# A change to a kernel

A Trainium2 kernel in Tile for eight cores. Each change is traced through the code before it is run; then its result is given, and at the end why.

## The inputs

From the reference program:

~~~python
kernel_name = 'mk_seq_postln_d2_jaxref_r8_9a316b'
~~~

The reference program's inputs, by name, type and shape, before any split over the cores:

~~~text
L0_attn_x: bfloat16 [16, 256, 128]
L0_attn_q_w: bfloat16 [16, 64, 128]
L0_attn_q_b: bfloat16 [16, 1, 64]
L0_attn_k_w: bfloat16 [16, 64, 128]
L0_attn_k_b: bfloat16 [16, 1, 64]
L0_attn_v_w: bfloat16 [16, 64, 128]
L0_attn_v_b: bfloat16 [16, 1, 64]
L0_attn_l_w: bfloat16 [128, 1024]
L0_attn_l_b: bfloat16 [1, 128]
L0_ffn_gate_w: bfloat16 [64, 128]
L0_ffn_gate_bias: bfloat16 [64]
L0_ffn_Wg: bfloat16 [64, 88, 128]
L0_ffn_Wu: bfloat16 [64, 88, 128]
L0_ffn_Wd: bfloat16 [64, 128, 88]
L0_ffn_Sg: bfloat16 [176, 128]
L0_ffn_Su: bfloat16 [176, 128]
L0_ffn_Sd: bfloat16 [128, 176]
L1_attn_wq: bfloat16 [128, 128]
L1_attn_bq: bfloat16 [128]
L1_attn_wk: bfloat16 [128, 128]
L1_attn_bk: bfloat16 [128]
L1_attn_wv: bfloat16 [128, 128]
L1_attn_bv: bfloat16 [128]
L1_attn_wo: bfloat16 [128, 128]
L1_attn_bo: bfloat16 [128]
L1_attn_rot_cos: bfloat16 [512, 4]
L1_attn_rot_sin: bfloat16 [512, 4]
L1_ffn_CB: bfloat16 [128, 128]
L1_ffn_SCB: bfloat16 [128]
L1_ffn_bias: bfloat16 [128]
~~~

## The kernel

This version passes the check below.

~~~python
import contextlib
import numpy as np
import ml_dtypes
import concourse.bass as bass
from concourse import mybir
BF = mybir.dt.bfloat16
F32 = mybir.dt.float32
AF = mybir.ActivationFunctionType
OP = mybir.AluOpType
AX = mybir.AxisListType
def input_shard_spec():
    return {"L0_attn_x": (("core_a", "core_b", "hbm"), None, None)}
def _consts():
    ident = np.eye(128, dtype=np.float32)
    sel = np.zeros((128, 4, 128), np.float32)
    for eg in range(4):
        for p in range(128):
            sel[eg * 16 + p // 8, eg, p] = 1.0
    p = np.arange(128)
    kmask = np.zeros((128, 64), np.float32)
    kmask[:] = (((p % 32) // 8)[:, None] == (np.arange(64) // 16)[None, :])
    vmask = np.zeros((128, 32), np.float32)
    vmask[:] = (((p % 64) // 16)[:, None] == (np.arange(32) // 8)[None, :])
    rep8 = (np.arange(128)[None, :] % 8 == p[:, None]).astype(np.float32)
    hsel = ((p % 32)[:, None] == ((p % 64) // 16)[None, :]).astype(np.float32)
    cen = np.eye(128, dtype=np.float32) - 1.0 / 128.0
    return np.concatenate([ident, sel.reshape(128, 512), kmask, vmask, rep8, cen, hsel], axis=1)
def kernel(tc, ins, outs):
    nc = tc.nc
    out = outs[0]
    PE, DVE, ACT, POOL, SP = nc.tensor, nc.vector, nc.scalar, nc.gpsimd, nc.sync
    cst_d = nc.inline_tensor(_consts().astype(ml_dtypes.bfloat16), name="cst_bf")
    id32_d = nc.inline_tensor(np.eye(128, dtype=np.float32), name="cst_id32")
    with (
        tc.sbuf_pool(name="w", bufs=1) as W,
        tc.sbuf_pool(name="work", bufs=2) as S,
        tc.psum_pool(name="ps", bufs=4) as PS,
        tc.psum_pool(name="pm", bufs=2) as PM,
        tc.psum_pool(name="pacc", bufs=2) as PA,
        contextlib.ExitStack() as stack,
        tc.manual_schedule(),
    ):
        def wt(shape, name, d=BF):
            return W.tile(shape, d, name=name)
        def mm(name="mm", d=F32):
            return PM.tile([128, 2048 // (4 if d == F32 else 2)], d, name=name, tag="mm")
        def sb(name="s"):
            return PS.tile([128, 512], F32, name=name, tag="s")
        x_d = ins["L0_attn_x"]
        xT = wt([128, 512], "xT")
        wkT = wt([128, 1024], "wkT")
        wqT = wt([128, 1024], "wqT")
        wvT = wt([128, 1024], "wvT")
        kb = wt([128, 8], "kb")
        vb = wt([128, 1024], "vb")
        cst = wt([128, 128 + 512 + 64 + 32 + 128 + 128 + 128], "cst")
        ident = cst[:, 0:128]
        sel = cst[:, 128:640].rearrange("p (g q) -> p g q", g=4)
        kmask = cst[:, 640:704]
        vmask = cst[:, 704:736]
        rep8 = cst[:, 736:864]
        cen = cst[:, 864:992]
        hsel = cst[:, 992:1120]
        id32 = wt([128, 128], "id32", F32)
        xtok = wt([128, 4, 128], "xtok")
        def hpd(k):
            return ins[k][:, :, :].rearrange("h p d -> (h p) d")
        def bload(eng, key, n, name, pool=None):
            t = (pool or wt)([128, n], name)
            eng.dma_start(out=t[:], in_=ins[key][:, :].flatten().partition_broadcast(128)
                          if len(ins[key].shape) == 2 else ins[key][:].partition_broadcast(128))
            return t
        wdn = [wt([128, 16, 88], f"wdn{g}") for g in range(4)]
        lwT = wt([128, 8, 128], "lwT")
        gwT = wt([128, 64], "gwT")
        sgT = wt([128, 176], "sgT")
        suT = wt([128, 176], "suT")
        wgT = [wt([128, 128, 11], f"wgT{g}") for g in range(4)]
        wuT = [wt([128, 128, 11], f"wuT{g}") for g in range(4)]
        sdn = wt([128, 176], "sdn")
        def load_wdn(g):
            SP.dma_start(out=wdn[g][:], in_=ins["L0_ffn_Wd"][g * 16:(g + 1) * 16].rearrange("e h i -> h e i"))
        idb = wt([128, 128], "idb")
        ACT.dma_start(
            out=xtok[:].rearrange("p (b i) d -> p b (i d)", b=2),
            in_=x_d[:, :, :].rearrange("b (p i) d -> p b (i d)", i=2))
        ACT.dma_start(out=idb[:], in_=cst_d[:, 0:128])
        POOL.dma_start(out=kb[:], in_=ins["L0_attn_k_b"][:, :, :].flatten().rearrange("(a q) -> q a", q=128))
        mhalf = wt([128, 2], "mhalf", F32)
        POOL.memset(mhalf[:], -0.5)
        SP.dma_start_transpose(wkT[:], hpd("L0_attn_k_w"))
        SP.dma_start_transpose(wqT[:], hpd("L0_attn_q_w"))
        SP.dma_start_transpose(wvT[:], hpd("L0_attn_v_w"))
        SP.dma_start(out=vb[:], in_=ins["L0_attn_v_b"][:, :, :].flatten().partition_broadcast(128))
        lb = bload(POOL, "L0_attn_l_b", 128, "lb")
        POOL.dma_start(out=id32[:], in_=id32_d[:, :])
        gb = bload(POOL, "L0_ffn_gate_bias", 64, "gb")
        SP.dma_start(out=cst[:], in_=cst_d[:, :])
        load_wdn(0)
        SP.dma_start_transpose(lwT[:], ins["L0_attn_l_w"][:, :])
        SP.dma_start_transpose(gwT[:], ins["L0_ffn_gate_w"][:, :])
        SP.dma_start_transpose(sgT[:], ins["L0_ffn_Sg"][:, :])
        SP.dma_start_transpose(suT[:], ins["L0_ffn_Su"][:, :])
        SP.dma_start(out=sdn[:], in_=ins["L0_ffn_Sd"][:, :])
        for g in range(4):
            SP.dma_start_transpose(wgT[g][:].rearrange("d p a -> d (p a)"),
                                   ins["L0_ffn_Wg"][g * 16:(g + 1) * 16].rearrange("e i d -> (e i) d"))
            SP.dma_start_transpose(wuT[g][:].rearrange("d p a -> d (p a)"),
                                   ins["L0_ffn_Wu"][g * 16:(g + 1) * 16].rearrange("e i d -> (e i) d"))
            if g < 3:
                load_wdn(g + 1)
        sq = {}
        for k in ("wk", "wq", "wv", "wo"):
            sq[k] = wt([128, 128], k + "T1")
            SP.dma_start_transpose(sq[k][:], ins["L1_attn_" + k][:, :])
        cbT0 = wt([128, 128], "cbT0")
        SP.dma_start_transpose(cbT0[:], ins["L1_ffn_CB"][:, :])
        for b in range(2):
            xp = mm("xp", BF)
            for i in range(2):
                PE.transpose(xp[:, i * 128:(i + 1) * 128], xtok[:, 2 * b + i, :], idb[:])
            DVE.tensor_copy(xT[:, b * 256:(b + 1) * 256].rearrange("d (p i) -> d i p", i=2),
                            xp[:, :256].rearrange("d (i p) -> d i p", i=2))
        gbh = wt([128, 64], "gbh", F32)
        POOL.tensor_scalar(gbh[:], gb[:], 0.5, None, op0=OP.add)
        xr = wt([128, 4, 128], "xr", F32)
        POOL.tensor_tensor(xr[:], xtok[:], lb[:].unsqueeze(1).to_broadcast([128, 4, 128]), op=OP.add)
        dmy = wt([128, 1], "dmy", F32)
        wdT = [wt([128, 11, 128], f"wdT{g}") for g in range(4)]
        sdT = wt([128, 2, 128], "sdT")
        def prep_wd(k):
            tp = mm("wdp", BF)
            if k == 6:
                for s in range(2):
                    PE.transpose(tp[:88, s * 128:(s + 1) * 128], sdn[:, s * 88:(s + 1) * 88], ident)
                DVE.tensor_copy(sdT[:88].rearrange("p s h -> p (s h)"), tp[:88, :256])
                return
            idx = list(range(k * 8, min(k * 8 + 8, 44)))
            for n, t in enumerate(idx):
                g, a = divmod(t, 11)
                PE.transpose(tp[:, n * 128:(n + 1) * 128],
                             wdn[g][:].rearrange("h e i -> h (e i)")[:, a:1408:11], ident)
            n0 = 0
            while n0 < len(idx):
                g, a = divmod(idx[n0], 11)
                n1 = n0
                while n1 < len(idx) and idx[n1] // 11 == g:
                    n1 += 1
                DVE.tensor_copy(wdT[g][:, a:a + n1 - n0, :],
                                tp[:, n0 * 128:n1 * 128].rearrange("p (a h) -> p a h", h=128))
                n0 = n1
        P1 = {}
        def load_l1():
            P1["bo"] = bload(SP, "L1_attn_bo", 128, "bo")
            P1["scb"] = bload(SP, "L1_ffn_SCB", 128, "scb")
            P1["fb"] = bload(SP, "L1_ffn_bias", 128, "fb")
            P1["bocol"] = wt([128, 1], "bocol")
            SP.dma_start(out=P1["bocol"][:], in_=ins["L1_attn_bo"][:].unsqueeze(1))
            P1["won"] = wt([128, 128], "won")
            SP.dma_start(out=P1["won"][:], in_=ins["L1_attn_wo"][:, :])
            bvr = P1["bvr"] = wt([128, 64], "bvr")
            r8 = P1["r8"] = wt([8, 34], "r8")
            SP.dma_start(out=r8[:, 0:16], in_=ins["L1_attn_bq"][:].rearrange("(c d) -> d c", d=8))
            SP.dma_start(out=r8[:, 16:32], in_=ins["L1_attn_bk"][:].rearrange("(c d) -> d c", d=8))
            for two in range(2):
                SP.dma_start(out=r8[two:8:2, 32:33], in_=ins["L1_attn_rot_cos"][256].unsqueeze(1))
                SP.dma_start(out=r8[two:8:2, 33:34], in_=ins["L1_attn_rot_sin"][256].unsqueeze(1))
            for half in range(2):
                SP.dma_start(
                    out=bvr[half * 64:(half + 1) * 64, :].rearrange("p (j d) -> p j d", d=8),
                    in_=ins["L1_attn_bv"][:].rearrange("(j c d) -> c j d", c=2, d=8)[half].partition_broadcast(64))
            csd = P1["csd"] = wt([128, 8], "csd")
            SP.dma_start(out=csd[:, 0:4], in_=ins["L1_attn_rot_cos"][256].partition_broadcast(128))
            SP.dma_start(out=csd[:, 4:8], in_=ins["L1_attn_rot_sin"][256].partition_broadcast(128))
        load_l1()
        wks = wt([128, 16, 4, 8], "wks")
        wqs = wt([128, 16, 4, 8], "wqs")
        MB = wt([128, 16, 64], "MB")
        cbT = wt([128, 128], "cbT")
        W2 = wt([128, 128], "W2")
        WO2 = wt([128, 128], "WO2")
        eps = wt([128, 1], "eps", F32)
        POOL.memset(eps[:], 1e-5)
        r8s = wt([128, 34], "r8s", F32)
        bqr = r8s[:, 0:16]
        def prep_l1():
            sq2 = wt([128, 8], "sq2", F32)
            csd = P1["csd"]
            POOL.tensor_tensor(sq2[:], csd[:], csd[:], op=OP.mult)
            c2 = wt([128, 4], "c2", F32)
            POOL.tensor_tensor(c2[:], sq2[:, 0:4], sq2[:, 4:8], op=OP.add)
            kscale = wt([128, 4], "kscale", F32)
            POOL.tensor_scalar(kscale[:], c2[:], float(1.0 / np.sqrt(8.0)), None, op0=OP.mult)
            wk_sc = wt([128, 128], "wk_sc")
            POOL.tensor_tensor(
                wk_sc[:].rearrange("m (c k two) -> m c k two", c=16, two=2),
                sq["wk"][:].rearrange("m (c k two) -> m c k two", c=16, two=2),
                kscale[:].unsqueeze(1).unsqueeze(3).to_broadcast([128, 16, 4, 2]), op=OP.mult)
            POOL.tensor_copy(wks[:], wk_sc[:].rearrange("m (c d) -> m c d", d=8).unsqueeze(2).to_broadcast([128, 16, 4, 8]))
            POOL.tensor_copy(wqs[:], sq["wq"][:].rearrange("m (c d) -> m c d", d=8).unsqueeze(2).to_broadcast([128, 16, 4, 8]))
            r8p = mm("r8p")
            PE.matmul(r8p[:, :34], rep8[:8], P1["r8"][:], start=True, stop=True)
            DVE.tensor_copy(r8s[:], r8p[:, :34])
            cq2 = wt([128, 2], "cq2", F32)
            POOL.tensor_tensor(cq2[:], r8s[:, 32:34], r8s[:, 32:34], op=OP.mult)
            krow = wt([128, 1], "krow", F32)
            POOL.tensor_tensor(krow[:], cq2[:, 0:1], cq2[:, 1:2], op=OP.add)
            bks = wt([128, 16], "bks", F32)
            POOL.tensor_scalar(bks[:], r8s[:, 16:32], krow[:], float(1.0 / np.sqrt(8.0)), op0=OP.mult, op1=OP.mult)
            POOL.tensor_tensor(MB[:], kmask.unsqueeze(1).to_broadcast([128, 16, 64]),
                               bks[:].unsqueeze(2).to_broadcast([128, 16, 64]), op=OP.mult)
            sc127 = wt([128, 128], "sc127", F32)
            POOL.tensor_scalar(sc127[:], P1["scb"][:], 1.0 / 127.0, None, op0=OP.mult)
            POOL.tensor_tensor(cbT[:], cbT0[:], sc127[:], op=OP.mult)
        def prep_w2():
            wp = mm("wp")
            PE.matmul(wp[:, :128], cen, cbT[:], start=True, stop=False)
            PE.matmul(wp[:, :128], cen, ident, start=False, stop=True)
            ACT.activation(W2[:], wp[:, :128], AF.Copy)
            wp2 = mm("wp2")
            PE.matmul(wp2[:, :128], P1["won"][:], W2[:], start=True, stop=True)
            ACT.activation(WO2[:], wp2[:, :128], AF.Copy)
        def layernorm(zp, res, y):
            z = S.tile([128, 2, 128], F32, name="z")
            DVE.tensor_tensor(z[:], zp, res, op=OP.add)
            st = S.tile([128, 2, 6], F32, name="st")
            mv = S.tile([128, 2, 2], F32, name="mv")
            for i in range(2):
                DVE.bn_stats(st[:, i, :], z[:, i, :])
            for i in range(2):
                DVE.bn_aggr(mv[:, i, :], st[:, i, :])
            ve = S.tile([128, 2], F32, name="ve")
            POOL.tensor_scalar(ve[:], mv[:, :, 1], 1e-5, None, op0=OP.add)
            rs = S.tile([128, 2], F32, name="rs")
            POOL.tensor_tensor(rs[:], ve[:], mhalf[:], op=OP.pow)
            for i in range(2):
                DVE.tensor_scalar(y[:, i, :], z[:, i, :], mv[:, i, 0:1], rs[:, i:i + 1],
                                  op0=OP.subtract, op1=OP.mult)
        every = wt([128, 2, 8, 256], "every")
        mine = wt([128, 2, 256], "mine")
        ccs = []
        col = contextlib.ExitStack()
        def enter_collective():
            ccs.append(col.enter_context(
                tc.collective(replica_groups=[list(range(8))], shared_outs=[every[:]], sems=2)))
        DEN_LO, DEN_HI = 1.0e-15, 1.0e25
        N_OK = 128 * 576
        ok = wt([128, 576], "ok")
        den0s = wt([128, 64], "den0s", F32)
        ones = wt([128, 1], "ones")
        POOL.memset(ones[:], 1.0)
        total = wt([1, 1], "total", F32)
        total_i = wt([1, 1], "total_i", mybir.dt.int32)
        def in_range(eng, flag, v, lo, hi):
            n = flag.shape[1]
            le = S.tile([128, n], BF, name=f"le{n}")
            eng.tensor_scalar(le[:], v, hi, None, op0=OP.is_le)
            if eng is DVE:
                DVE.scalar_tensor_tensor(flag, v, lo, le[:], op0=OP.is_ge, op1=OP.mult)
            else:
                ge = S.tile([128, n], BF, name=f"ge{n}")
                eng.tensor_scalar(ge[:], v, lo, None, op0=OP.is_ge)
                eng.tensor_tensor(flag, ge[:], le[:], op=OP.mult)
        def count_ok():
            cp = mm("count")
            PE.matmul(cp[:1, 0:256], ones[:], ok[:, 64:320], start=True, stop=False)
            PE.matmul(cp[:1, 0:256], ones[:], ok[:, 320:576], start=False, stop=False)
            PE.matmul(cp[:1, 0:64], ones[:], ok[:, 0:64], start=False, stop=True)
            junk = S.tile([1, 256], F32, name="junk")
            ACT.activation(junk[:], cp[:1, 0:256], AF.Copy, accum_out=total[:])
            POOL.tensor_copy(total_i[:], total[:])
        def forward(safe):
            def prep(f, *a):
                if not safe:
                    f(*a)
            l0 = contextlib.ExitStack()
            W0 = l0.enter_context(tc.sbuf_pool(name="l0", bufs=1))
            def w0(shape, name, d=BF):
                return W0.tile(shape, d, name=name)
            NEG, POS = -1.0e30, 1.0e30
            gsx = wt([128, 4, 12], "gsx", F32)
            POOL.memset(gsx[:], NEG)
            V = w0([128, 4, 1024], "V")
            qT = w0([128, 8, 512], "qT")
            kT = w0([128, 8, 512], "kT")
            den0 = wt([128, 2, 8, 2, 2], "den0", F32)
            rden0 = wt([128, 2, 8, 2, 2], "rden0", F32)
            ctxT = w0([128, 8, 512], "ctxT")
            x1 = wt([128, 4, 128], "x1", F32)
            x1T = wt([128, 512], "x1T")
            x1Tl = wt([128, 512], "x1Tl")
            def proj_qk(hp):
                kp = mm()
                PE.matmul(kp[:], wkT[:, hp * 128:(hp + 1) * 128], xT[:], start=True, stop=True)
                DVE.tensor_scalar(kT[:, hp, :], kp[:], kb[:, hp:hp + 1], None, op0=OP.add)
                qp = mm()
                PE.matmul(qp[:], wqT[:, hp * 128:(hp + 1) * 128], xT[:], start=True, stop=True)
                if hp < 2 or hp % 2:
                    ACT.activation(qT[:, hp, :], qp[:], AF.Copy)
                else:
                    DVE.tensor_copy(qT[:, hp, :], qp[:])
            def proj_v(tt, half):
                vp = mm()
                PE.matmul(vp[:], xT[:, tt * 128:(tt + 1) * 128], wvT[:, half * 512:(half + 1) * 512], start=True, stop=True)
                DVE.tensor_tensor(V[:, tt, half * 512:(half + 1) * 512], vp[:], vb[:, half * 512:(half + 1) * 512], op=OP.add)
            def scores(b, hp):
                E = W0.tile([128, 2, 2, 256], BF, name="E", bufs=6)
                sps = [sb("s0"), sb("s1")]
                for kt in range(2):
                    for hl in range(2):
                        r = slice(hl * 64, hl * 64 + 64)
                        c0 = b * 256 + kt * 128
                        PE.matmul(sps[hl][:, kt * 256:(kt + 1) * 256], kT[r, hp, c0:c0 + 128],
                                  qT[r, hp, b * 256:(b + 1) * 256], start=True, stop=True)
                if safe:
                    mx = W0.tile([128, 2, 2], F32, name="mx", bufs=2)
                    nmx = W0.tile([128, 2, 2], F32, name="nmx", bufs=2)
                    for hl in range(2):
                        DVE.tensor_reduce(mx[:, hl], sps[hl][:].rearrange("p (k q) -> p k q", k=2), axis=AX.X, op=OP.max)
                    DVE.tensor_scalar(nmx[:], mx[:], -0.125, None, op0=OP.mult)
                for hl in range(2):
                    for kt in range(2):
                        ACT.activation(E[:, hl, kt, :], sps[hl][:, kt * 256:(kt + 1) * 256], AF.Exp,
                                       bias=nmx[:, hl, kt:kt + 1] if safe else 0.0,
                                       scale=0.125, accum_out=den0[:, b, hp, kt, hl:hl + 1])
                return E
            cps = {}
            def scale_v(b, hp):
                DVE.reciprocal(rden0[:, b, hp], den0[:, b, hp])
                vs = W0.tile([128, 2, 2, 64], BF, name="vs", bufs=5)
                POOL.tensor_tensor(
                    vs[:], V[:, 2 * b:2 * b + 2, hp * 128:(hp + 1) * 128].rearrange("p k (h e) -> p k h e", h=2),
                    rden0[:, b, hp].unsqueeze(3).to_broadcast([128, 2, 2, 64]), op=OP.mult)
                return vs
            def ctx(b, hp, E, vs):
                if hp % 2 == 0:
                    cps[b] = PA.tile([128, 512], F32, name="cp", tag="acc")
                cp = cps[b]
                for kt in range(2):
                    for hl in range(2):
                        PE.matmul(cp[hl * 64:hl * 64 + 64, (hp % 2) * 256:(hp % 2) * 256 + 256], vs[:, kt, hl, :],
                                  E[:, hl, kt, :], start=(kt == 0), stop=(kt == 1))
                if hp % 2 == 1:
                    DVE.tensor_copy(ctxT[:, hp - 1:hp + 1, b * 256:(b + 1) * 256],
                                    cp[:].rearrange("p (h q) -> p h q", h=2))
            def oproj(b):
                yp = mm("yp")
                for i in range(2):
                    for hp in range(8):
                        PE.matmul(yp[:, i * 128:(i + 1) * 128], ctxT[:, hp, b * 256 + i:(b + 1) * 256:2], lwT[:, hp, :],
                                  start=(hp == 0), stop=(hp == 7))
                layernorm(yp[:, :256].rearrange("p (i d) -> p i d", i=2), xr[:, 2 * b:2 * b + 2, :], x1[:, 2 * b:2 * b + 2, :])
            def x1_t(b):
                tp = mm("tp")
                for i in range(2):
                    PE.transpose(tp[:, i * 128:(i + 1) * 128], x1[:, 2 * b + i, :], id32[:])
                cs = slice(b * 256, (b + 1) * 256)
                ACT.activation(x1T[:, cs], tp[:, :256], AF.Copy)
                DVE.tensor_tensor(x1Tl[:, cs], tp[:, :256], x1T[:, cs], op=OP.subtract)
            def half_tile(n, b):
                R, wg, wu, _ = weights(n)
                gu = sb("gu")
                cs = slice(b * 256, (b + 1) * 256)
                PE.matmul(gu[:R, 0:256], wg, x1T[:, cs], start=True, stop=True)
                PE.matmul(gu[:R, 256:512], wu, x1T[:, cs], start=True, stop=True)
                if b == 0:
                    live[n] = (S.tile([128, 512], BF, name="A0", bufs=HALF), S.tile([128, 512], BF, name="U0", bufs=HALF))
                A, U = live[n]
                ACT.activation(A[:R, cs], gu[:R, 0:256], AF.Silu)
                ACT.activation(U[:R, cs], gu[:R, 256:512], AF.Copy)
            tiles = [("s", s) for s in range(2)] + [(g, a) for g in range(4) for a in range(11)]
            NT, EARLY, HALF = len(tiles), 14, 8
            live = {}
            def weights(n):
                g, a = tiles[n]
                if g == "s":
                    return 88, sgT[:, a * 88:(a + 1) * 88], suT[:, a * 88:(a + 1) * 88], sdT[:88, a, :]
                return 128, wgT[g][:, :, a], wuT[g][:, :, a], wdT[g][:, a, :]
            steps = [(b, hp) for b in range(2) for hp in range(8)]
            extra = {0: [lambda: proj_v(0, 0), lambda: proj_v(1, 0)],
                     2: [lambda: proj_v(0, 1)], 3: [lambda: proj_v(1, 1)],
                     5: [lambda: proj_v(2, 0)], 6: [lambda: proj_v(3, 0)], 7: [lambda: prep(prep_wd, 0)],
                     8: [lambda: proj_v(2, 1), lambda: proj_v(3, 1)], 9: [lambda: prep(prep_wd, 1)], 10: [lambda: prep(prep_wd, 2)],
                     11: [lambda: prep(prep_wd, 3), lambda: prep(prep_wd, 6)],
                     12: [lambda: oproj(0)], 13: [lambda: prep(prep_wd, 4)], 14: [lambda: x1_t(0), lambda: prep(prep_wd, 5)]}
            pend, pend2 = [], []
            proj_qk(0)
            for n, (b, hp) in enumerate(steps):
                pend.append((b, hp, scores(b, hp)))
                if n == 0:
                    proj_qk(1)
                if b == 0 and hp + 2 < 8:
                    proj_qk(hp + 2)
                if len(pend) > 1:
                    pb, ph, E = pend.pop(0)
                    pend2.append((pb, ph, E, scale_v(pb, ph)))
                for f in extra.get(n, []):
                    f()
                if len(pend2) > 2:
                    ctx(*pend2.pop(0))
            pb, ph, E = pend.pop(0)
            pend2.append((pb, ph, E, scale_v(pb, ph)))
            half_tile(0, 0)
            half_tile(1, 0)
            ctx(*pend2.pop(0))
            half_tile(2, 0)
            ctx(*pend2.pop(0))
            half_tile(3, 0)
            ctx(*pend2.pop(0))
            half_tile(4, 0)
            oproj(1)
            for n in range(5, HALF):
                half_tile(n, 0)
            x1_t(1)
            prep(prep_l1)
            DVE.tensor_copy(den0s[:], den0[:].rearrange("p b h k l -> p (b h k l)"))
            lg = mm("lg")
            for tt in range(4):
                cs = slice(tt * 128, (tt + 1) * 128)
                PE.matmul(lg[:, tt * 64:(tt + 1) * 64], x1T[:, cs], gwT[:], start=True, stop=False)
                PE.matmul(lg[:, tt * 64:(tt + 1) * 64], x1Tl[:, cs], gwT[:], start=False, stop=True)
            th = wt([128, 256], "th", F32)
            ACT.activation(th[:], lg[:, :256], AF.Tanh, scale=0.5)
            sc = wt([128, 4, 64], "sc", F32)
            scc = wt([128, 4, 64], "scc", F32)
            DVE.scalar_tensor_tensor(scc[:], th[:].rearrange("p (a e) -> p a e", a=4), 0.5,
                                     gbh[:].unsqueeze(1).to_broadcast([128, 4, 64]), op0=OP.mult, op1=OP.add)
            DVE.tensor_scalar(sc[:].rearrange("p a e -> p (a e)"), th[:], 0.5, 0.5, op0=OP.mult, op1=OP.add)
            g3 = scc[:].rearrange("p a (g e) -> p (a g) e", e=8)
            hi = wt([128, 32, 4], "hi", F32)
            lo = wt([128, 32, 4], "lo", F32)
            DVE.tensor_tensor(hi[:], g3[:, :, 0:4], g3[:, :, 4:8], op=OP.max)
            DVE.tensor_tensor(lo[:], g3[:, :, 0:4], g3[:, :, 4:8], op=OP.min)
            for n in (2, 1):
                nh = wt([128, 32, n], f"hi{n}", F32)
                nl = wt([128, 32, n], f"lo{n}", F32)
                na = wt([128, 32, n], f"la{n}", F32)
                DVE.tensor_tensor(na[:], hi[:, :, 0:n], hi[:, :, n:2 * n], op=OP.min)
                DVE.tensor_tensor(nl[:], lo[:, :, 0:n], lo[:, :, n:2 * n], op=OP.max)
                DVE.tensor_tensor(nl[:], nl[:], na[:], op=OP.max)
                DVE.tensor_tensor(nh[:], hi[:, :, 0:n], hi[:, :, n:2 * n], op=OP.max)
                hi, lo = nh, nl
            DVE.tensor_tensor(gsx[:, :, 0:8], hi[:].rearrange("p (a g) o -> p a (g o)", a=4),
                              lo[:].rearrange("p (a g) o -> p a (g o)", a=4), op=OP.add)
            g8 = wt([128, 4, 8], "g8", F32)
            grep = wt([128, 4, 12], "grep", F32)
            for tt in range(4):
                DVE.max(g8[:, tt, :], gsx[:, tt, 0:8])
            DVE.memset(g8[:, :, 4:8], NEG)
            for tt in range(4):
                DVE.match_replace(grep[:, tt, :], g8[:, tt, :], gsx[:, tt, :], POS)
            gm = wt([128, 4, 8], "gm", F32)
            DVE.tensor_scalar(gm[:], grep[:, :, 0:8], 1.0e29, None, op0=OP.is_ge)
            msk = wt([128, 4, 64], "msk", F32)
            DVE.tensor_tensor(msk[:].rearrange("p a (g e) -> p (a g) e", e=8), g3,
                              gm[:].rearrange("p a g -> p (a g)").unsqueeze(2).to_broadcast([128, 32, 8]), op=OP.mult)
            e8 = wt([128, 4, 8], "e8", F32)
            rep = wt([128, 4, 64], "rep", F32)
            sw = wt([128, 4, 64], "sw", F32)
            swn = wt([128, 4], "swn", F32)
            for tt in range(4):
                DVE.max(e8[:, tt, :], msk[:, tt, :])
            for tt in range(4):
                DVE.match_replace(rep[:, tt, :], e8[:, tt, :], msk[:, tt, :], POS)
            for tt in range(4):
                DVE.scalar_tensor_tensor(sw[:, tt, :], rep[:, tt, :], 1.0e29, sc[:, tt, :], op0=OP.is_ge, op1=OP.mult,
                                         accum_out=swn[:, tt:tt + 1])
            swe = wt([128, 4], "swe", F32)
            DVE.tensor_scalar(swe[:], swn[:], 1e-20, None, op0=OP.add)
            swr = wt([128, 4], "swr", F32)
            DVE.reciprocal(swr[:], swe[:])
            rw = wt([128, 4, 64], "rw")
            for tt in range(4):
                DVE.tensor_scalar(rw[:, tt, :], sw[:, tt, :], swr[:, tt:tt + 1], 2.5, op0=OP.mult, op1=OP.mult)
            def rw_t():
                rwp = mm("rwp", BF)
                for tt in range(4):
                    PE.transpose(rwp[:64, tt * 128:(tt + 1) * 128], rw[:, tt, :], ident)
                DVE.tensor_copy(rwT[:], rwp[:64, :512])
            def rw_bcast(g):
                bp = mm("bp")
                PE.matmul(bp[:], sel[:64, g, :], rwT[:], start=True, stop=True)
                if g:
                    ACT.activation(rwb[g][:], bp[:], AF.Copy)
                else:
                    DVE.tensor_copy(rwb[g][:], bp[:])
            rwT = wt([64, 512], "rwT")
            rwb = [wt([128, 512], f"rwb{g}") for g in range(4)]
            l0.close()
            moe = contextlib.ExitStack()
            M = moe.enter_context(tc.sbuf_pool(name="moe", bufs=1))
            acc = PA.tile([128, 512], F32, name="acc", tag="acc")
            def up_gate(n, by_act):
                R, wg, wu, _ = weights(n)
                pool = mm if n % 3 == 2 and n >= EARLY else sb
                gp, up = pool("gp"), pool("up")
                PE.matmul(gp[:R], wg, x1T[:], start=True, stop=True)
                PE.matmul(up[:R], wu, x1T[:], start=True, stop=True)
                A = M.tile([128, 512], BF, name="A", bufs=EARLY - HALF + 7)
                ACT.activation(A[:R], gp[:R], AF.Silu)
                if by_act:
                    U = M.tile([128, 512], BF, name="U", bufs=EARLY - HALF + 6)
                    ACT.activation(U[:R], up[:R], AF.Copy)
                    up = U
                live[n] = (A, up)
            def gate1(n, eng):
                R = weights(n)[0]
                A, U = live[n]
                g = tiles[n][0]
                if g == "s":
                    H = M.tile([128, 512], BF, name="H", bufs=10)
                    DVE.tensor_tensor(H[:R], U[:R], A[:R], op=OP.mult)
                    live[n] = (H, None)
                    return
                B = M.tile([128, 512], BF, name="B", bufs=8)
                if eng is POOL:
                    POOL.tensor_tensor(B[:], U[:], rwb[g][:], op=OP.mult)
                    live[n] = (B, A[:])
                else:
                    DVE.tensor_tensor(B[:], U[:], A[:], op=OP.mult)
                    live[n] = (B, rwb[g][:])
            def gate2(n):
                B, other = live[n]
                if other is not None:
                    H = M.tile([128, 512], BF, name="H", bufs=10)
                    DVE.tensor_tensor(H[:], B[:], other, op=OP.mult)
                    live[n] = (H, None)
                ready.append(n)
            order, ready = [], []
            def down(n):
                R, _, _, wd = weights(n)
                H, _ = live.pop(n)
                for tt in range(4):
                    PE.matmul(acc[:, tt * 128:(tt + 1) * 128], H[:R, tt * 128:(tt + 1) * 128], wd,
                              start=(len(order) == 0 and tt == 0), stop=(len(order) == NT - 1 and tt == 3))
                order.append(n)
            for n in range(HALF):
                half_tile(n, 1)
            for n in range(HALF, EARLY - 1):
                up_gate(n, True)
            gate1(0, DVE)
            rw_t()
            gate1(1, DVE)
            rw_bcast(0)
            up_gate(EARLY - 1, True)
            ready += [0, 1]
            gate1(2, POOL)
            for m in (3, 4):
                gate1(m, DVE)
            for m in (3, 4):
                gate2(m)
            rw_bcast(1)
            back = list(range(5, EARLY))
            fast, slow, prev = [], [(EARLY + 1, 2)], None
            for n in range(EARLY, NT + 1):
                if n < NT:
                    up_gate(n, n % 2 == 0)
                    if n % 2 == 0:
                        gate1(n, POOL)
                while len(ready) > 2:
                    down(ready.pop(0))
                if prev is not None and prev % 2:
                    gate1(prev, DVE)
                if back and n % 5 in (0, 2):
                    m = back.pop(0)
                    if n % 5:
                        gate1(m, DVE)
                        fast.append(m)
                    else:
                        gate1(m, POOL)
                        slow.append((n + 2, m))
                if fast:
                    gate2(fast.pop(0))
                if prev is not None:
                    if prev % 2:
                        fast.append(prev)
                    else:
                        slow.append((n + 1, prev))
                while slow and slow[0][0] <= n:
                    gate2(slow.pop(0)[1])
                prev = n
                if n in (EARLY + 2, EARLY + 8):
                    rw_bcast(2 if n == EARLY + 2 else 3)
                if n == EARLY + 10:
                    prep(prep_w2)
                if n == EARLY + 14 and not safe:
                    in_range(POOL, ok[:, 0:64], den0s[:], DEN_LO, DEN_HI)
            rest = fast + [m for _, m in slow]
            for m in back:
                gate1(m, DVE)
                if rest:
                    gate2(rest.pop(0))
                rest.append(m)
                while len(ready) > 2:
                    down(ready.pop(0))
            for m in rest:
                gate2(m)
            for m in ready:
                down(m)
            ACT.preload_act_table_set("natural_log_exp_and_others")
            moe.close()
            l1 = contextlib.ExitStack()
            W1 = l1.enter_context(tc.sbuf_pool(name="l1", bufs=1))
            def w1(shape, name, d=BF):
                return W1.tile(shape, d, name=name)
            if not safe:
                enter_collective()
            x2 = w1([128, 4, 128], "x2")
            x2r = w1([128, 4, 128], "x2r", F32)
            x2T = w1([128, 2, 256], "x2T")
            Kb = w1([128, 2, 16, 64], "Kb")
            Qm = w1([128, 2, 16, 4, 16], "Qm")
            Qa = w1([128, 2, 16, 2, 16], "Qa")
            Qs = w1([128, 2, 16, 16], "Qs")
            Qf = w1([128, 2, 2, 16, 8], "Qf")
            Vn = w1([128, 8, 64], "Vn")
            Vb = w1([128, 8, 8, 32], "Vb")
            x2bT = w1([128, 2, 256], "x2bT")
            Qr = w1([128, 2, 8, 64], "Qr")
            wv_e = sq["wv"][:].rearrange("m (j c d) -> m c j d", c=2, d=8)
            kmb = kmask.unsqueeze(1).to_broadcast([128, 8, 64])
            bo, fb, bvr = P1["bo"], P1["fb"], P1["bvr"]
            def stats(z, on_act=True):
                st = S.tile([128, 2, 6], F32, name="st")
                mv = S.tile([128, 2, 2], F32, name="mv")
                for i in range(2):
                    DVE.bn_stats(st[:, i, :], z[:, i, :])
                for i in range(2):
                    DVE.bn_aggr(mv[:, i, :], st[:, i, :])
                lv = S.tile([128, 2], F32, name="lv")
                rs = S.tile([128, 2], F32, name="rs")
                if on_act:
                    ACT.activation(lv[:], mv[:, :, 1], AF.Ln, bias=eps[:])
                    ACT.activation(rs[:], lv[:], AF.Exp, scale=-0.5)
                else:
                    POOL.tensor_scalar(lv[:], mv[:, :, 1], 1e-5, None, op0=OP.add)
                    POOL.tensor_tensor(rs[:], lv[:], mhalf[:], op=OP.pow)
                return mv, rs
            def normed(y, z, mv, rs):
                for i in range(2):
                    DVE.tensor_scalar(y[:, i, :], z[:, i, :], mv[:, i, 0:1], rs[:, i:i + 1],
                                      op0=OP.subtract, op1=OP.mult)
            def ln2_z(b):
                z = S.tile([128, 2, 128], F32, name="z")
                DVE.tensor_tensor(z[:], acc[:, b * 256:(b + 1) * 256].rearrange("p (i d) -> p i d", i=2),
                                  x1[:, 2 * b:2 * b + 2, :], op=OP.add)
                return z
            def x2_transpose(b):
                tp = mm("tp2", BF)
                for i in range(2):
                    PE.transpose(tp[:, i * 128:(i + 1) * 128], x2[:, 2 * b + i, :], ident)
                src = tp[:, :256].rearrange("d (i p) -> d i p", i=2)
                dst = x2T[:, b, :].rearrange("d (p i) -> d i p", i=2)
                DVE.tensor_copy(dst, src)
            def l1_res(b):
                bs = slice(2 * b, 2 * b + 2)
                POOL.tensor_tensor(x2bT[:, b], x2T[:, b], P1["bocol"][:].to_broadcast([128, 256]), op=OP.add)
                POOL.tensor_tensor(x2r[:, bs, :], x2[:, bs, :], bo[:].unsqueeze(1).to_broadcast([128, 2, 128]), op=OP.add)
            def l1_proj(b, wsrc, half, pool):
                kp = pool("kp")
                for c8 in range(8):
                    c = half * 8 + c8
                    for g in range(4):
                        PE.matmul(kp[g * 32:(g + 1) * 32, c8 * 64:(c8 + 1) * 64],
                                  wsrc[:, c].rearrange("m h d -> m (h d)"),
                                  x2T[:, b, g * 64:(g + 1) * 64], start=True, stop=True)
                return kp[:].rearrange("r (c t) -> r c t", c=8)
            def l1_k(b, half):
                cs = slice(half * 8, half * 8 + 8)
                DVE.tensor_tensor(Kb[:, b, cs], l1_proj(b, wks, half, mm), kmb, op=OP.mult)
                DVE.tensor_tensor(Kb[:, b, cs], Kb[:, b, cs], MB[:, cs], op=OP.add)
            def l1_q(b, half, pool=None):
                kp = l1_proj(b, wqs, half, pool or mm)
                if b == 0:
                    ACT.activation(Qr[:, half], kp, AF.Copy)
                    kp = Qr[:, half]
                return lambda: DVE.tensor_tensor(
                    Qm[:, b, half * 8:half * 8 + 8].rearrange("r c h t -> r c (h t)"), kp, kmb, op=OP.mult)
            def l1_qfin(b):
                DVE.tensor_tensor(Qa[:, b].rearrange("r c h t -> r c (h t)"),
                                  Qm[:, b, :, 0:2].rearrange("r c h t -> r c (h t)"),
                                  Qm[:, b, :, 2:4].rearrange("r c h t -> r c (h t)"), op=OP.add)
                DVE.tensor_tensor(Qs[:, b], Qa[:, b, :, 0], Qa[:, b, :, 1], op=OP.add)
                DVE.tensor_tensor(Qf[:, b].rearrange("r i t c -> r c i t"),
                                  Qs[:, b].rearrange("r (c i) t -> r c i t", i=2),
                                  bqr.rearrange("r (c i) -> r c i", i=2).unsqueeze(3).to_broadcast([128, 8, 2, 16]),
                                  op=OP.add)
            def l1_v(b):
                vp = mm("vp1")
                for g in range(4):
                    for c2i in range(2):
                        PE.matmul(vp[c2i * 64:(c2i + 1) * 64, g * 64:(g + 1) * 64],
                                  x2T[:, b, g * 64:(g + 1) * 64], wv_e[:, c2i], start=True, stop=True)
                DVE.tensor_tensor(Vn[:, b * 4:b * 4 + 4], vp[:, :256].rearrange("p (a f) -> p a f", a=4),
                                  bvr[:].unsqueeze(1).to_broadcast([128, 4, 64]), op=OP.add)
                for a in range(b * 4, b * 4 + 4):
                    POOL.tensor_tensor(Vb[:, a].rearrange("p j (h d) -> p j h d", d=8),
                                       Vn[:, a].rearrange("p (j d) -> p j d", d=8).unsqueeze(2).to_broadcast([128, 8, 4, 8]),
                                       vmask.rearrange("p (h d) -> p h d", d=8).unsqueeze(1).to_broadcast([128, 8, 4, 8]),
                                       op=OP.mult)
            nmT = w1([128, 2, 256], "nmT")
            def l1_max(b):
                mh = S.tile([128, 2, 2, 4, 4], F32, name="mh")
                for g in range(4):
                    r = slice(g * 32, (g + 1) * 32)
                    for i in range(2):
                        for half in range(2):
                            sp = sb("smax")
                            PE.matmul(sp[:], Qf[r, b, i].rearrange("r t c -> r (t c)"),
                                      Kb[r, b, half * 8:half * 8 + 8].rearrange("r c t -> r (c t)"),
                                      start=True, stop=True, tile_position=(g * 32, 0))
                            DVE.tensor_reduce(mh[:, half, i, g], sp[:].rearrange("q (c h t) -> q h c t", c=8, h=4),
                                              axis=AX.XY, op=OP.max)
                nm = S.tile([128, 2, 4, 32], BF, name="nm")
                POOL.memset(nm[:], 0.0)
                for i in range(2):
                    top = S.tile([128, 4, 4], F32, name="top")
                    DVE.tensor_tensor(top[:], mh[:, 0, i], mh[:, 1, i], op=OP.max)
                    DVE.tensor_scalar(nm[:, i, :, 0:4], top[:], -1.0, None, op0=OP.mult)
                tp = mm("tpm", BF)
                for i in range(2):
                    PE.transpose(tp[:, i * 128:(i + 1) * 128], nm[:, i].rearrange("q g h -> q (g h)"), ident)
                DVE.tensor_copy(nmT[:, b], tp[:, :256])
            def l1_scores(b, jp):
                if safe and jp == 0:
                    l1_k(b, 1)
                    l1_max(b)
                E1 = W1.tile([128, 4, 512], BF, name="E1", bufs=3)
                sps = [sb(f"l1s{g}") for g in range(4)]
                for g in range(4):
                    for j2 in range(2):
                        j = jp * 2 + j2
                        r = slice(g * 32, (g + 1) * 32)
                        PE.matmul(sps[g][:, j2 * 256:(j2 + 1) * 256],
                                  Kb[r, b, 2 * j:2 * j + 2, :].rearrange("r c t -> r (c t)"),
                                  Qf[r, b].rearrange("r i t c -> r (i t c)"), start=True, stop=not safe,
                                  tile_position=(g * 32, 0))
                        if safe:
                            PE.matmul(sps[g][:, j2 * 256:(j2 + 1) * 256], hsel[r, :], nmT[r, b], start=False, stop=True,
                                      tile_position=(g * 32, 0))
                for g in range(4):
                    ACT.activation(E1[:, g, :], sps[g][:], AF.Exp)
                return E1
            nds = {}
            def l1_pv(b, jp, E1):
                if jp == 0:
                    nds[b] = PA.tile([128, 512], F32, name="nd", tag="acc")
                nd = nds[b]
                for j2 in range(2):
                    j = jp * 2 + j2
                    for wi in range(2):
                        for g in range(4):
                            r = slice(g * 32, (g + 1) * 32)
                            PE.matmul(nd[r, wi * 256:(wi + 1) * 256],
                                      Vb[:, b * 4 + g, j, :] if wi == 0 else vmask,
                                      E1[:, g, j2 * 256:(j2 + 1) * 256],
                                      start=(j == 0 and wi == 0), stop=(j == 7 and wi == 1),
                                      tile_position=(0, g * 32))
            def l1_o(b):
                nd = nds[b]
                rd = S.tile([128, 256], F32, name="rd")
                if b == 0:
                    DVE.reciprocal(rd[:], nd[:, 256:512])
                    if not safe:
                        in_range(DVE, ok[:, 64:320], nd[:, 256:512], DEN_LO, DEN_HI)
                else:
                    ld = S.tile([128, 256], F32, name="ld")
                    ACT.activation(ld[:], nd[:, 256:512], AF.Ln)
                    ACT.activation(rd[:], ld[:], AF.Exp, scale=-1.0)
                    if not safe:
                        in_range(POOL, ok[:, 320:576], ld[:], float(np.log(DEN_LO)), float(np.log(DEN_HI)))
                oT = S.tile([128, 256], BF, name="oT")
                DVE.tensor_tensor(oT[:], nd[:, 0:256], rd[:], op=OP.mult)
                return oT
            def l1_out(b, oT):
                bs = slice(2 * b, 2 * b + 2)
                yp = mm("yp1")
                fp = mm("fp")
                for i in range(2):
                    PE.matmul(yp[:, i * 128:(i + 1) * 128], oT[:, i * 128:(i + 1) * 128], sq["wo"][:], start=True, stop=True)
                for i in range(2):
                    PE.matmul(fp[:, i * 128:(i + 1) * 128], x2bT[:, b, i:256:2], W2[:], start=(i == 0), stop=False)
                for i in range(2):
                    PE.matmul(fp[:, i * 128:(i + 1) * 128], oT[:, i * 128:(i + 1) * 128], WO2[:], start=False, stop=(i == 1))
                z = S.tile([128, 2, 128], F32, name="z")
                DVE.tensor_tensor(z[:], yp[:, :256].rearrange("p (i d) -> p i d", i=2), x2r[:, bs, :], op=OP.add)
                _, rs = stats(z, b == 1)
                if b == 1 and not safe:
                    count_ok()
                z4 = S.tile([128, 2, 128], F32, name="z4")
                for i in range(2):
                    DVE.scalar_tensor_tensor(z4[:, i, :], fp[:, i * 128:(i + 1) * 128], rs[:, i:i + 1], fb[:],
                                             op0=OP.mult, op1=OP.add)
                mv, rs = stats(z4, b == 1)
                normed(mine[:, b].rearrange("p (i d) -> p i d", i=2), z4, mv, rs)
            z0 = ln2_z(0)
            s0 = stats(z0)
            z1 = ln2_z(1)
            normed(x2[:, 0:2, :], z0, *s0)
            x2_transpose(0)
            s1 = stats(z1)
            l1_k(0, 0)
            q0 = l1_q(0, 0, sb)
            q1 = l1_q(0, 1, sb)
            q0()
            q1()
            l1_qfin(0)
            l1_v(0)
            E = {(0, 0): l1_scores(0, 0)}
            normed(x2[:, 2:4, :], z1, *s1)
            x2_transpose(1)
            if not safe:
                l1_k(0, 1)
            l1_res(0)
            def piece1():
                l1_v(1)
                l1_k(1, 0)
            def piece3():
                l1_q(1, 1)()
                l1_qfin(1)
            def piece4():
                if not safe:
                    l1_k(1, 1)
                l1_res(1)
            def piece6():
                l1_out(0, oTs.pop(0))
            pieces = {0: piece1, 1: lambda: l1_q(1, 0)(), 2: piece3, 3: piece4, 5: piece6}
            oTs = []
            seq = [(b, jp) for b in range(2) for jp in range(4)]
            for n, s_ in enumerate(seq):
                if n < 7:
                    E[seq[n + 1]] = l1_scores(*seq[n + 1])
                if n in pieces:
                    pieces[n]()
                l1_pv(*s_, E.pop(s_))
                if n == 3:
                    oTs.append(l1_o(0))
            l1_out(1, l1_o(1))
            l1.close()
        forward(False)
        n_ok = nc.values_load(total_i[0:1, 0:1], min_val=0, max_val=N_OK)
        with tc.If(n_ok < N_OK, preferred_fallthrough_block=False):
            forward(True)
        cc = ccs[0]
        for b in range(2):
            cc.remote_dma_broadcast_einops(every[:, b], mine[:, b], remote_sem=cc.sems[b], repeat="R p f -> S p R f")
        for b in range(2):
            cc.wait_inc(cc.sems[b], 16, acquire=[every[:, b]])
        col.close()
        for b in range(2):
            SP.dma_start(
                out=out[:, :, :].rearrange("(r b) (p i) d -> b p r (i d)", b=2, i=2)[b], in_=every[:, b])
~~~

## The check

Each version is built for the chip and then run in the instruction-level simulator with its race detector on. The run must end, and the outputs must be finite and agree with the reference within bounds. A version can fail by a data race, a semaphore race, a deadlock, NaN or inf, wrong values, a read of memory that it has not written, or a refusal by the build. The simulator fills memory that was never written with NaN and refuses most reads of bytes that still belong to an earlier tile. Tile gives a tile its slot at its first write; tiles of one tag take their slots in the order in which the code first writes them, while other ready work may be reordered; a deadlock over slots is found when the kernel is built.

## Change 1, to the kernel above

~~~diff
--- before.py
+++ after.py
@@ -220,7 +220,7 @@
             wp2 = mm("wp2")
             PE.matmul(wp2[:, :128], P1["won"][:], W2[:], start=True, stop=True)
             ACT.activation(WO2[:], wp2[:, :128], AF.Copy)
-        def layernorm(zp, res, y):
+        def layernorm(zp, res, y, fill):
             z = S.tile([128, 2, 128], F32, name="z")
             DVE.tensor_tensor(z[:], zp, res, op=OP.add)
             st = S.tile([128, 2, 6], F32, name="st")
@@ -233,6 +233,7 @@
             POOL.tensor_scalar(ve[:], mv[:, :, 1], 1e-5, None, op0=OP.add)
             rs = S.tile([128, 2], F32, name="rs")
             POOL.tensor_tensor(rs[:], ve[:], mhalf[:], op=OP.pow)
+            fill()
             for i in range(2):
                 DVE.tensor_scalar(y[:, i, :], z[:, i, :], mv[:, i, 0:1], rs[:, i:i + 1],
                                   op0=OP.subtract, op1=OP.mult)
@@ -295,7 +296,7 @@
                 DVE.tensor_scalar(kT[:, hp, :], kp[:], kb[:, hp:hp + 1], None, op0=OP.add)
                 qp = mm()
                 PE.matmul(qp[:], wqT[:, hp * 128:(hp + 1) * 128], xT[:], start=True, stop=True)
-                if hp < 2 or hp % 2:
+                if hp % 2 == 0 or hp == 1:
                     ACT.activation(qT[:, hp, :], qp[:], AF.Copy)
                 else:
                     DVE.tensor_copy(qT[:, hp, :], qp[:])
@@ -343,13 +344,13 @@
                 if hp % 2 == 1:
                     DVE.tensor_copy(ctxT[:, hp - 1:hp + 1, b * 256:(b + 1) * 256],
                                     cp[:].rearrange("p (h q) -> p h q", h=2))
-            def oproj(b):
+            def oproj(b, fill):
                 yp = mm("yp")
                 for i in range(2):
                     for hp in range(8):
                         PE.matmul(yp[:, i * 128:(i + 1) * 128], ctxT[:, hp, b * 256 + i:(b + 1) * 256:2], lwT[:, hp, :],
                                   start=(hp == 0), stop=(hp == 7))
-                layernorm(yp[:, :256].rearrange("p (i d) -> p i d", i=2), xr[:, 2 * b:2 * b + 2, :], x1[:, 2 * b:2 * b + 2, :])
+                layernorm(yp[:, :256].rearrange("p (i d) -> p i d", i=2), xr[:, 2 * b:2 * b + 2, :], x1[:, 2 * b:2 * b + 2, :], fill)
             def x1_t(b):
                 tp = mm("tp")
                 for i in range(2):
@@ -377,12 +378,12 @@
                     return 88, sgT[:, a * 88:(a + 1) * 88], suT[:, a * 88:(a + 1) * 88], sdT[:88, a, :]
                 return 128, wgT[g][:, :, a], wuT[g][:, :, a], wdT[g][:, a, :]
             steps = [(b, hp) for b in range(2) for hp in range(8)]
-            extra = {0: [lambda: proj_v(0, 0), lambda: proj_v(1, 0)],
-                     2: [lambda: proj_v(0, 1)], 3: [lambda: proj_v(1, 1)],
-                     5: [lambda: proj_v(2, 0)], 6: [lambda: proj_v(3, 0)], 7: [lambda: prep(prep_wd, 0)],
-                     8: [lambda: proj_v(2, 1), lambda: proj_v(3, 1)], 9: [lambda: prep(prep_wd, 1)], 10: [lambda: prep(prep_wd, 2)],
-                     11: [lambda: prep(prep_wd, 3), lambda: prep(prep_wd, 6)],
-                     12: [lambda: oproj(0)], 13: [lambda: prep(prep_wd, 4)], 14: [lambda: x1_t(0), lambda: prep(prep_wd, 5)]}
+            extra = {1: [lambda: proj_v(0, 0), lambda: proj_v(1, 0)],
+                     3: [lambda: proj_v(0, 1)], 4: [lambda: proj_v(1, 1)], 6: [lambda: prep(prep_wd, 0)],
+                     7: [lambda: proj_v(2, 0), lambda: proj_v(3, 0)], 8: [lambda: prep(prep_wd, 1)],
+                     9: [lambda: proj_v(2, 1)], 10: [lambda: proj_v(3, 1)], 11: [lambda: prep(prep_wd, 2)],
+                     12: [lambda: oproj(0, lambda: prep(prep_wd, 6))], 13: [lambda: prep(prep_wd, 3)],
+                     14: [lambda: x1_t(0)], 15: [lambda: prep(prep_wd, 4)]}
             pend, pend2 = [], []
             proj_qk(0)
             for n, (b, hp) in enumerate(steps):
@@ -391,11 +392,11 @@
                     proj_qk(1)
                 if b == 0 and hp + 2 < 8:
                     proj_qk(hp + 2)
+                for f in extra.get(n, []):
+                    f()
                 if len(pend) > 1:
                     pb, ph, E = pend.pop(0)
                     pend2.append((pb, ph, E, scale_v(pb, ph)))
-                for f in extra.get(n, []):
-                    f()
                 if len(pend2) > 2:
                     ctx(*pend2.pop(0))
             pb, ph, E = pend.pop(0)
@@ -408,7 +409,7 @@
             half_tile(3, 0)
             ctx(*pend2.pop(0))
             half_tile(4, 0)
-            oproj(1)
+            oproj(1, lambda: prep(prep_wd, 5))
             for n in range(5, HALF):
                 half_tile(n, 0)
             x1_t(1)
@@ -557,7 +558,7 @@
                     up_gate(n, n % 2 == 0)
                     if n % 2 == 0:
                         gate1(n, POOL)
-                while len(ready) > 2:
+                while len(ready) > (2 if n < NT - 5 else 2 + n - (NT - 5)):
                     down(ready.pop(0))
                 if prev is not None and prev % 2:
                     gate1(prev, DVE)
~~~

### Trace

1. The hunks, in order.
   - `layernorm` gains a `fill` argument, called after `rs` and before the two normalising `DVE.tensor_scalar` lines.
   - `proj_qk`: the engine of the `qT` copy changes by `hp`; it reads a `mm` PSUM tile and writes `qT`.
   - `oproj` gains `fill` and passes it on.
   - `extra`: new step numbers for `proj_v`, `prep_wd`; tags `mm`, buffers `V`, `wdT`, `sdT`.
   - The step loop runs extras before `scale_v` instead of after.
   - `oproj(1, lambda: prep(prep_wd, 5))`.
   - The drain of `ready` is relaxed for late `n`; pool tag `H` (bufs=10).

2. Call signatures. `layernorm` is called only in `oproj`, which passes `fill`. `oproj` is called at step 12 and after the loop, both with a lambda. In `forward(True)`, `prep` does nothing, so `fill()` is then a call without instructions. No argument is missing.

3. Can `fill` inside `layernorm` deadlock on the `mm` slots? PM has bufs=2. `oproj` takes `yp`, and its only reader is `DVE.tensor_tensor(z[:], zp, res, op=OP.add)`, which is written before `fill()`. The fill takes one tile `wdp`; its transposes need a slot held by an earlier `mm` tile, whose readers all precede it in code. The later `tensor_scalar` lines read `z`, `mv` and `rs`, which are SBUF. The DVE copies of `wdp` stand in front of these lines and wait only on PE. PE's transposes wait on `wdn`, `ident` or `sdn` loads and a slot, none of which needs the normalised `y`. No cycle. The fill allocates nothing from `S`, so `z`, `st`, `mv`, `ve`, `rs` do not rotate under `layernorm`.

4. The `qT` copy. The new test `hp % 2 == 0 or hp == 1` gives ACT for 0, 1, 2, 4, 6 and DVE for 3, 5, 7. Each `hp` is written exactly once. Both engines may read PSUM, as the Trainium skill's PSUM page states, and the output is bf16 in SBUF, so the 4-byte PSUM write rule is untouched. Each `mm` tile occupies a whole bank, and the accesses to it are ordered by its dependencies. `scores(b, hp)` reads `qT[r, hp]` at least two steps later in code, except `hp` 0 and 1, which are written before their scores as well.

5. Is `V` written before `scale_v` reads it? At step n, `scale_v` handles entry n−1.
   - Step 1: extras run first, `proj_v(0,0)` and `proj_v(1,0)`, then `scale_v(0,0)` reads `V[:, 0:2, 0:128]`. This holds only because the extras moved above `scale_v`; both edits are present.
   - Half 1 of batch 0 (columns 512 up) is first read by `scale_v(0,4)` at step 5; `proj_v(0,1)` is at 3 and `proj_v(1,1)` at 4.
   - Batch 1 half 0 is first read by `scale_v(1,0)` at step 9; written at step 7.
   - Batch 1 half 1 is first read by `scale_v(1,4)` at step 13; written at 9 and 10.
   All eight (tt, half) pairs occur once.

6. Is `ctxT` complete at `oproj(0)`? `pend2` first exceeds 2 at step 3, popping entry 0, so step n pops entry n−3. Entry 7, `(0,7)`, is handled at step 10, and its odd `hp` copies `ctxT[:, 6:8, 0:256]`. `oproj(0)` is at 12, now ahead of that step's own `ctx`, but that one is entry 9. For batch 1, three entries remain after the loop and the three `ctx(*pend2.pop(0))` lines precede `oproj(1)`. `x1_t(0)` at 14 follows `oproj(0)`.

7. Slots of `E` (6) and `vs` (5). At `scores` of step n, the live entries are n−3 and n−2 in `pend2`, n−1 in `pend`, plus the new one: four. `vs` reaches three in `pend2`. The reordering within the step does not change these counts.

8. Is every `wdT` part prepared? `prep_wd` runs with k=0 at step 6, 1 at 8, 2 at 11, 6 at 12 (fill), 3 at 13, 4 at 15, 5 in the fill of `oproj(1)`. Index ranges of 8 cover 0–39 for k=0–4, and k=5 covers 40–43: 44 tiles, four groups of 11. `steps` has 16 entries, so key 15 is reached. First read of `wdT` or `sdT` is in `down`, after all of them. `half_tile` calls `weights(n)` but uses only `R`, `wg` and `wu`.

9. The relaxed drain: can ten `H` slots run out before a `down` that frees one? NT = 46, so NT−5 = 41; thresholds are 2 at n≤41, then 3, 4, 5, 6, 7 for n=42..46. `back` holds nine entries popped at n=15, 17, 20, 22, 25, 27, 30, 32, 35, so it is empty long before 41.
   - n=37 is the bunched trip: at n=35 `slow` got (37,13) ahead of (36,34), so trip 37 starts draining to 2 and adds 35, 13 and 34, giving 5. The next trip drains to 2.
   - n=40: drain to 2, `slow` gives 38: 3; `fast` = [39].
   - n=41: drain to 2, `gate2(39)`: 3.
   - n=42: 3 is not above 3; 40 comes: 4.
   - n=43: 4 is not above 4; 41: 5.
   - n=44: 42: 6. n=45: 43: 7.
   - n=46: 7 is not above 7; `gate1(45, DVE)`, then 44 from `slow`: 8; `fast` = [45].
   - After the loop `rest` = [45], `back` is empty, and `gate2(45)` makes 9.
   Nine live `H` tiles against ten slots; no first write waits for a `down` that stands later. That closes with one slot spare.

10. Do `A`, `U`, `B` suffer? Their last readers are `gate1` and `gate2`, whose places in the loop are unchanged; `down` reads only `H`. The PSUM tiles `gp` and `up` are freed by ACT or by `gate1(prev, DVE)`, which does not wait on the deferred downs.

11. Accumulation in `acc`. `ready` is still first in first out, so the `down` order is the same. `start` is set at `len(order) == 0 and tt == 0`, `stop` at `len(order) == NT - 1 and tt == 3`; the final loop `for m in ready: down(m)` empties the nine. The 46 contributions are each added once, before `ln2_z` reads `acc`.

12. Weighing. No new memory is reserved, no collective or semaphore line changes, and all new orders keep writer before reader. The riskiest access is the `H` write of `gate2(45)`, with eight others live, closed by `bufs=10`; next is `scale_v(0,0)` at step 1, closed by the extras loop now standing before it. The forecast is that the version passes.

Verdict before the run: it passes the check (chance of passing: 95 in 100).

### Result

The version passed the check.

## Why change 1 passed

A near version read memory that it had not written, or went out of bounds:

~~~text
concourse.bass_interp.WorkerFailure: Worker process crashed during simulation: 1 (exit code 1), 2 (exit code 1), 3 (exit code 1), 4 (exit code 1), 5 (exit code 1), 6 (exit code 1), 7 (exit code 1), 8 (exit code 1)
Worker 1 raised RuntimeError: Attempt to read data for sbuf tensor V_243 (id: 72) accessed memory that's uninitialized
(The other workers' errors are in this exception's `raised`, and on stderr.)
~~~

From that version to this one:

~~~diff
--- before.py
+++ after.py
@@ -393,9 +393,9 @@
                 if b == 0 and hp + 2 < 8:
                     proj_qk(hp + 2)
+                for f in extra.get(n, []):
+                    f()
                 if len(pend) > 1:
                     pb, ph, E = pend.pop(0)
                     pend2.append((pb, ph, E, scale_v(pb, ph)))
-                for f in extra.get(n, []):
-                    f()
                 if len(pend2) > 2:
                     ctx(*pend2.pop(0))
~~~

The place that could most easily break is the first read of `V`. The change moves `proj_v(0, 0)` and `proj_v(1, 0)` from key 0 to key 1 of `extra`. At trip 1 `pend` holds two entries, so `scale_v(0, 0)` runs in that same trip. Its `POOL.tensor_tensor` reads `V[:, 0:2, 0:128]`.

What keeps it right is the other edit: `for f in extra.get(n, []):` now stands above `if len(pend) > 1:`. Both projections are therefore written earlier in code than the read, and Tile's tracking orders the pair.

The near version differs only in having that loop below `scale_v`. Its message, "sbuf tensor V_243" accessed memory "that's uninitialized", is that case. The message names the tensor and not the reader, but only `scale_v` reads `V`, and only its call for `(0, 0)` can come too early: the later pieces of `V` are written at trips 3, 4, 7, 9 and 10 and first read at 5, 9 and 13, in either order of the loops. In the kernel before the change, key 0 put the two projections a whole trip ahead of the read.

The deciding rule comes from the code and the message: a dependency runs from a write to a read only if the write is traced first. The other tight place, `H`, reaches nine live tiles of `bufs=10`.

On a chip. No chip run of this version is shown, and a pass in the simulator leaves that open.

The trace in hindsight. The forecast was right, and step 5 decided it: it paired the new keys of `extra` with the trips of `scale_v` and said the order holds only because the extras moved up. The near run confirms exactly that dependence. No step's conclusion fails, though two wordings mislead. Step 6 says `oproj(0)` is "now ahead" of its step's `ctx`, but the extras stood ahead of `ctx` before the change too. Step 9 calls n=37 "the bunched trip", but trips 17, 22, 27 and 32 also leave five in `ready`. On recount, step 9's `ready` lengths come out at 3 after n=41, 8 after n=46 and 9 after `gate2(45)`; step 6's first `ctx` falls at trip 3, with three entries left after the loop. The pass settles the doubts of steps 3 and 9 about build-time deadlock over the `mm` and `H` slots. No step rested on a left-out line.

To carry over. When a change moves a producer to a later trip of a software-pipelined loop, find the trip of its first consumer; if they coincide, check which of the two stands first in the loop body.
